# A change to a kernel

A Trainium2 kernel in Tile. Each change is traced through the code before it is run; then its result is given, and at the end why.

## The inputs

The reference program's inputs, by name, type and shape:

~~~text
L0_attn_x: float32 [1, 2048, 512]
L0_attn_Wq: float32 [2048, 512]
L0_attn_Wk: float32 [512, 512]
L0_attn_Wv: float32 [512, 512]
L0_attn_Wo: float32 [512, 2048]
L0_ffn_w_cls: float32 [64, 512]
L0_ffn_bias: float32 [64]
L0_ffn_w_gate_up: float32 [32, 512, 512]
L0_ffn_w_down: float32 [32, 256, 512]
~~~

## The kernel

This version passes the check below.

~~~python
from contextlib import ExitStack
import concourse.bass as bass
import concourse.tile as tile
from concourse import mybir
from concourse.bass import ts
from concourse.masks import make_identity
from concourse._compat import with_exitstack
F32 = mybir.dt.float32
I32 = mybir.dt.int32
BF16 = mybir.dt.bfloat16
AF = mybir.ActivationFunctionType
ALU = mybir.AluOpType
AX = mybir.AxisListType
PSUM = bass.MemoryType.PSUM
DRAM = bass.MemoryType.DRAM
P = 128
S = 2048
D = 512
H = 16
G = 4
R = H // G
HD = 128
SB = 512
NSB = S // SB
NC = SB // P
KD = D // P
E = 32
EZ = 64
TOPK = 8
CAP = 256
Q = 4
NQ = E // Q
SL = P // Q
C2 = SL + P
NCOL = NQ + 2 * E
FI = 256
NU = 10
AHEAD_W = 5
SCALE = 1.5
BIG = 16384.0
NONE = 4096
LISTED = S // P - 2
NS = P * NCOL
XW = D + E
XR = S + P
@with_exitstack
def linattn_moe(
    ctx: ExitStack,
    tc: tile.TileContext,
    x: bass.AP,
    wqT: bass.AP,
    wkT: bass.AP,
    wvT: bass.AP,
    woT: bass.AP,
    wcT: bass.AP,
    bias: bass.AP,
    wgu: bass.AP,
    wdn: bass.AP,
    cosT: bass.AP,
    sinT: bass.AP,
    out: bass.AP,
):
    nc = tc.nc
    dram = ctx.enter_context(tc.tile_pool(name="dram", bufs=1, space=DRAM))
    const = ctx.enter_context(tc.tile_pool(name="const", bufs=1))
    rows = dram.tile([XR, XW], F32, name="rows")
    acc = dram.tile([XR, D], F32, name="acc")
    slots = [dram.tile([NS, 1], I32, name=f"slots{k}") for k in range(TOPK)]
    recip = [[dram.tile([R, SL, P], F32, name=f"recip_{sb}_{g}") for g in range(G)] for sb in range(NSB)]
    ident = const.tile([P, P], F32, name="ident")
    make_identity(nc, ident)
    causal = const.tile([P, P], F32, name="causal")
    nc.gpsimd.memset(causal, 1.0)
    nc.gpsimd.affine_select(
        out=causal, in_=causal, compare_op=ALU.is_ge, fill=0.0, base=0,
        pattern=[[1, P]], channel_multiplier=-1,
    )
    before = const.tile([P, P], F32, name="before")
    nc.gpsimd.memset(before, 1.0)
    nc.gpsimd.affine_select(
        out=before, in_=before, compare_op=ALU.is_gt, fill=0.0, base=0,
        pattern=[[1, P]], channel_multiplier=-1,
    )
    ones = const.tile([P, P], F32, name="ones")
    nc.gpsimd.memset(ones, 1.0)
    pick = const.tile([P, NC, SL], F32, name="pick")
    nc.gpsimd.memset(pick, 0.0)
    for c in range(NC):
        nc.gpsimd.memset(pick[:, c, c : c + 1], 1.0)
    zend = const.tile([P, G], F32, name="zend")
    mhalf = const.tile([P, NC], F32, name="mhalf")
    nc.gpsimd.memset(mhalf, -0.5)
    off_e = const.tile([P, E], F32, name="off_e")
    nc.gpsimd.iota(off_e, pattern=[[-1, NQ], [-SL * NCOL, Q]], base=int(BIG), channel_multiplier=0,
                   allow_small_or_imprecise_dtypes=True)
    off_2 = const.tile([P, E], F32, name="off_2")
    nc.gpsimd.iota(off_2, pattern=[[1 - 2 * Q, NQ], [SL * NCOL - 2, Q]], base=SL * NCOL - NQ,
                   channel_multiplier=0, allow_small_or_imprecise_dtypes=True)
    places = const.tile([P, SL], F32, name="places")
    nc.gpsimd.iota(places, pattern=[[1, SL]], base=0, channel_multiplier=0,
                   allow_small_or_imprecise_dtypes=True)
    tok2 = const.tile([P, S // P, 2], BF16, name="tok2")
    nc.gpsimd.iota(tok2[:, :, 0], pattern=[[0, S // P]], base=0, channel_multiplier=1,
                   allow_small_or_imprecise_dtypes=True)
    nc.gpsimd.iota(tok2[:, :, 1], pattern=[[1, S // P]], base=-NONE // P, channel_multiplier=0,
                   allow_small_or_imprecise_dtypes=True)
    held = const.tile([P, NQ, 2], F32, name="held")
    nc.gpsimd.memset(held, 0.0)
    nobody_f = const.tile([P, NQ], F32, name="nobody_f")
    nc.gpsimd.iota(nobody_f, pattern=[[0, NQ]], base=S, channel_multiplier=1,
                   allow_small_or_imprecise_dtypes=True)
    bits = const.tile([P, E // 2], F32, name="bits")
    nc.gpsimd.memset(bits[:, 0:1], 1.0)
    for i in (1, 2, 4, 8):
        nc.gpsimd.tensor_scalar(bits[:, i : 2 * i], bits[:, :i], float(2 ** i), None, ALU.mult)
    mine = const.tile([P, Q], F32, name="mine")
    nc.gpsimd.memset(mine, 0.0)
    for j in range(Q):
        nc.gpsimd.memset(mine[ts(j, SL), j : j + 1], 1.0)
    tok = const.tile([P, S // P], I32, name="tok")
    nc.gpsimd.iota(tok, pattern=[[P, S // P]], base=0, channel_multiplier=1)
    nobody = const.tile([P, NCOL], I32, name="nobody")
    nc.gpsimd.iota(nobody, pattern=[[0, NCOL]], base=S, channel_multiplier=1)
    selcum = const.tile([P, E], F32, name="selcum")
    nc.gpsimd.memset(selcum, 0.0)
    bias_r = const.tile([P, EZ], F32, name="bias_r")
    wc = const.tile([P, KD, EZ], F32, name="wc")
    idx = const.tile([P, 2 * E], I32, name="idx")
    idx_8b = const.tile([P, TOPK, NQ], I32, name="idx_8b")
    idx_m_f = const.tile([P, NQ], F32, name="idx_m_f")
    ai_last = const.tile([P, TOPK], I32, name="ai_last")
    flags = const.tile([P, 4], I32, name="flags")
    slots_v = [t.rearrange("(p j) o -> p (j o)", p=P) for t in slots]
    units = ctx.enter_context(tc.tile_pool(name="units", bufs=NU))
    weights = {}
    more_units = []
    def load_pair(i):
        home = units if i % 5 < 3 else more_units[0]
        tag = "unit" if home is units else "more"
        for e in (2 * i, 2 * i + 1):
            gu = home.tile([P, KD, 2, FI // P, P], F32, tag=tag, name=f"gu_{e}")
            nc.sync.dma_start(out=gu.rearrange("p k a c f -> p k (a c f)"),
                              in_=wgu[e].rearrange("(k p) f -> p k f", p=P))
            weights[e] = gu
        dn = home.tile([P, 2, FI // P, D], F32, tag=tag, name=f"dn_{i}")
        for j in range(2):
            nc.sync.dma_start(out=dn[:, j], in_=wdn[2 * i + j].rearrange("(k p) f -> p k f", p=P))
            weights[2 * i + j] = weights[2 * i + j], dn[:, j]
    def list_further(ch, ai):
        for k in range(TOPK):
            nc.gpsimd.indirect_dma_start(
                out=slots[k][:, :],
                out_offset=bass.IndirectOffsetOnAxis(ap=ai[:, k : k + 1], axis=0),
                in_=tok[:, ch : ch + 1],
                in_offset=None,
                bounds_check=NS - 1,
                oob_is_err=False,
            )
    with ExitStack() as ph:
        wts = ph.enter_context(tc.tile_pool(name="wts", bufs=1))
        blk = ph.enter_context(tc.tile_pool(name="blk", bufs=2))
        xnp = ph.enter_context(tc.tile_pool(name="xnp", bufs=1))
        qkp = ph.enter_context(tc.tile_pool(name="qkp", bufs=2))
        zp = ph.enter_context(tc.tile_pool(name="zp", bufs=1))
        rdp = ph.enter_context(tc.tile_pool(name="rdp", bufs=NC))
        rowp = ph.enter_context(tc.tile_pool(name="rowp", bufs=NC))
        vap = ph.enter_context(tc.tile_pool(name="vap", bufs=NC))
        otp = ph.enter_context(tc.tile_pool(name="otp", bufs=G))
        stp = ph.enter_context(tc.tile_pool(name="stp", bufs=2))
        tmp = ph.enter_context(tc.tile_pool(name="tmp", bufs=2))
        sml = ph.enter_context(tc.tile_pool(name="sml", bufs=2))
        p_tr = ph.enter_context(tc.tile_pool(name="p_tr", bufs=2, space=PSUM))
        p_pj = ph.enter_context(tc.tile_pool(name="p_pj", bufs=2, space=PSUM))
        p_sc = ph.enter_context(tc.tile_pool(name="p_sc", bufs=1, space=PSUM))
        p_o = ph.enter_context(tc.tile_pool(name="p_o", bufs=2, space=PSUM))
        p_ms = ph.enter_context(tc.tile_pool(name="p_ms", bufs=1, space=PSUM))
        def load_row(ch, use):
            t = rowp.tile([P, D], F32, tag="row", name=f"x{use}_{ch}")
            nc.sync.dma_start(out=t, in_=x[ts(ch, P), :])
            return t
        def load_block(sb):
            xs = [load_row(sb * NC + c, "n") for c in range(NC)]
            if sb == 0:
                first_weights()
            cs = blk.tile([P, SB], F32, tag="cs", name=f"cs_{sb}")
            nc.sync.dma_start(out=cs, in_=cosT[:, ts(sb, SB)])
            sn = blk.tile([P, SB], F32, tag="sn", name=f"sn_{sb}")
            nc.sync.dma_start(out=sn, in_=sinT[:, ts(sb, SB)])
            return xs, cs, sn
        wk = units.tile([P, KD, G * HD], F32, tag="unit", name="wk")
        wv = units.tile([P, KD, G * HD], F32, tag="unit", name="wv")
        wq = [units.tile([P, KD, R * HD], F32, tag="unit", name=f"wq_{g}") for g in range(G)]
        wo = [units.tile([P, R, D], F32, tag="unit", name=f"wo_{g}") for g in range(G)]
        def first_weights():
            nc.sync.dma_start(out=wk, in_=wkT.rearrange("(k p) o -> p k o", p=P))
            nc.sync.dma_start(out=wq[0], in_=wqT[:, ts(0, R * HD)].rearrange("(k p) o -> p k o", p=P))
        blocks = {0: load_block(0)}
        nc.sync.dma_start(out=wv, in_=wvT.rearrange("(k p) o -> p k o", p=P))
        for g in range(1, G):
            nc.sync.dma_start(out=wq[g], in_=wqT[:, ts(g, R * HD)].rearrange("(k p) o -> p k o", p=P))
        for g in range(G):
            nc.sync.dma_start(out=wo[g], in_=woT[ts(g, R * HD), :].rearrange("(h p) o -> p h o", p=P))
        nc.sync.dma_start(out=wc, in_=wcT.rearrange("(k p) o -> p k o", p=P))
        nc.sync.dma_start(out=bias_r, in_=bias.to_broadcast([P, EZ]))
        def rstd_of(var, n, name):
            v = sml.tile([P, n], F32, tag=f"lnv{n}", name=f"lnv_{name}")
            nc.vector.tensor_scalar(v, var, 1e-5, None, ALU.add)
            r = sml.tile([P, n], F32, tag=f"lnr{n}", name=f"lnr_{name}")
            rstd_of.last = nc.gpsimd.tensor_tensor(r, v, mhalf[:, :n], ALU.pow)
            return r
        def norm_block(sb):
            xs, _, _ = blocks[sb]
            mv = sml.tile([P, NC, 2], F32, tag="mv4", name=f"mv_{sb}")
            for c in range(NC):
                st = sml.tile([P, 6], F32, tag="st", name=f"st_{sb}_{c}")
                nc.vector.bn_stats(st, xs[c])
                nc.vector.bn_aggr(mv[:, c, :], st)
            rstd = rstd_of(mv[:, :, 1], NC, f"{sb}")
            xT = xnp.tile([P, KD, SB], F32, tag="xT", name=f"xT_{sb}")
            for c in range(NC):
                xn = xs[c]
                nc.vector.tensor_scalar(
                    xn, xn, mv[:, c, 0:1], rstd[:, c : c + 1], ALU.subtract, ALU.mult
                )
                pt = p_tr.tile([P, KD, P], F32, tag="tr", name=f"pxt_{sb}_{c}")
                for k in range(KD):
                    nc.tensor.transpose(pt[:, k, :], xn[:, ts(k, P)], ident)
                nc.scalar.copy(xT[:, :, ts(c, P)], pt)
            return xT
        def values(sb, c, xT):
            pv = p_pj.tile([P, G, HD], F32, tag="pj", name=f"pv_{sb}_{c}")
            pvf = pv.rearrange("p g d -> p (g d)")
            for k in range(KD):
                nc.tensor.matmul(pvf, lhsT=xT[:, k, ts(c, P)], rhs=wv[:, k, :],
                                 start=(k == 0), stop=(k == KD - 1))
            va = vap.tile([P, G, HD], F32, tag="va", name=f"va_{sb}_{c}")
            nc.scalar.copy(va, pv)
            return va
        def rope_feature(dst, ps, sb, name):
            _, cs, sn = blocks[sb]
            b = tmp.tile([P, SB], F32, tag="rb", name=f"rb_{name}")
            hh = HD // 2
            nc.vector.tensor_tensor(dst, ps, cs, ALU.mult)
            nc.vector.tensor_tensor(b[:hh], ps[hh:], sn[hh:], ALU.mult)
            nc.vector.tensor_tensor(b[hh:], ps[:hh], sn[:hh], ALU.mult)
            nc.vector.tensor_tensor(dst, dst, b, ALU.add)
            nc.vector.tensor_scalar(b, dst, 0.0, None, ALU.min)
            nc.scalar.activation(b, b, AF.Exp)
            nc.vector.scalar_tensor_tensor(dst, dst, 0.0, b, ALU.max, ALU.add)
        def project(sb, g, xT):
            kT = qkp.tile([P, SB], F32, tag="kT", name=f"kT_{sb}_{g}")
            pk = p_pj.tile([P, SB], F32, tag="pj", name=f"pk_{sb}_{g}")
            for k in range(KD):
                nc.tensor.matmul(pk, lhsT=wk[:, k, ts(g, HD)], rhs=xT[:, k, :],
                                 start=(k == 0), stop=(k == KD - 1))
            rope_feature(kT, pk, sb, f"k{sb}_{g}")
            zT = zp.tile([P, SB], F32, tag="zT", name=f"zT_{sb}_{g}")
            nc.vector.tensor_tensor_scan(zT, ones[:, 0:1].to_broadcast([P, SB]), kT,
                                         zend[:, g : g + 1] if sb else 0.0, ALU.mult, ALU.add)
            if sb < NSB - 1:
                nc.scalar.copy(zend[:, g : g + 1], zT[:, SB - 1 :])
            qT = qkp.tile([P, R, SB], F32, tag="qT", name=f"qT_{sb}_{g}")
            for r in range(R):
                pq = p_pj.tile([P, SB], F32, tag="pj", name=f"pq_{sb}_{g}_{r}")
                for k in range(KD):
                    nc.tensor.matmul(pq, lhsT=wq[g][:, k, ts(r, HD)], rhs=xT[:, k, :],
                                     start=(k == 0), stop=(k == KD - 1))
                rope_feature(qT[:, r, :], pq, sb, f"q{sb}_{g}_{r}")
            pd = p_tr.tile([P, P], F32, tag="tr", name=f"pd_{sb}_{g}")
            for c in range(NC):
                cc = ts(c, P)
                qz = tmp.tile([P, R, P], F32, tag="qz", name=f"qz_{sb}_{g}_{c}")
                nc.vector.tensor_tensor(qz, qT[:, :, cc], zT[:, cc].unsqueeze(1).to_broadcast([P, R, P]),
                                        ALU.mult)
                for r in range(R):
                    nc.tensor.matmul(pd[ts(r, SL)], lhsT=pick[:, c, :], rhs=qz[:, r, :],
                                     start=(c == 0), stop=(c == NC - 1))
            rd = sml.tile([P, P], F32, tag="rd", name=f"rd_{sb}_{g}")
            nc.vector.tensor_scalar(rd, pd, 1e-6, None, ALU.add)
            nc.vector.reciprocal(rd, rd)
            nc.sync.dma_start(out=recip[sb][g].rearrange("r m t -> (r m) t"), in_=rd)
            rds = []
            for c in range(NC):
                t = rdp.tile([P, R, P], F32, tag="rds", name=f"rds_{sb}_{g}_{c}")
                nc.sync.dma_start(out=t, in_=recip[sb][g][:, c, :].unsqueeze(0).to_broadcast([P, R, P]))
                rds.append(t)
            return kT, qT, rds
        state = [None] * G
        def attend(sb, g, c, proj, va, oT):
            kT, qT, rds = proj
            n = f"{sb}_{g}_{c}"
            cc = ts(c, P)
            psc = p_sc.tile([P, R, P], F32, tag="sc", name=f"psc_{n}")
            nc.tensor.matmul(psc, lhsT=kT[:, cc], rhs=qT[:, :, cc], start=True, stop=True)
            at = tmp.tile([P, R, P], F32, tag="at", name=f"at_{n}")
            nc.vector.tensor_tensor(at, psc, causal.unsqueeze(1).to_broadcast([P, R, P]), ALU.mult)
            old = state[g]
            po = p_o.tile([P, R, P], F32, tag="o", name=f"po_{n}")
            if old is not None:
                nc.tensor.matmul(po, lhsT=old, rhs=qT[:, :, cc], start=True, stop=False)
            nc.tensor.matmul(po, lhsT=va[:, g, :], rhs=at, start=(old is None), stop=True)
            nc.vector.tensor_tensor(oT[:, :, cc], po, rds[c], ALU.mult)
            if sb < NSB - 1 or c < NC - 1:
                pk = p_tr.tile([P, HD], F32, tag="tr", name=f"pk_{n}")
                nc.tensor.transpose(pk, kT[:, cc], ident)
                kk = tmp.tile([P, HD], F32, tag="kk", name=f"kk_{n}")
                nc.scalar.copy(kk, pk)
                pst = p_ms.tile([P, HD], F32, tag="ms", name=f"pst_{n}")
                nc.tensor.matmul(pst, lhsT=kk, rhs=va[:, g, :], start=True, stop=True)
                new = stp.tile([P, HD], F32, tag=f"st{g}", name=f"state_{n}")
                if old is None:
                    nc.vector.tensor_copy(new, pst)
                else:
                    nc.vector.tensor_tensor(new, pst, old, ALU.add)
                state[g] = new
        def output(sb, c, oTs, between=None):
            ch = sb * NC + c
            x1 = load_row(ch, "1")
            px = p_pj.tile([P, D], F32, tag="pj", name=f"px_{ch}")
            for h in range(H):
                if between is not None and h == H // 2:
                    between()
                nc.tensor.matmul(px, lhsT=oTs[h // R][:, h % R, ts(c, P)], rhs=wo[h // R][:, h % R, :],
                                 start=(h == 0), stop=(h == H - 1))
            nc.vector.tensor_tensor(x1, px, x1, ALU.add)
            nc.scalar.dma_start(out=acc[ts(ch, P), :], in_=x1)
            st = sml.tile([P, 6], F32, tag="st", name=f"st2_{ch}")
            nc.vector.bn_stats(st, x1)
            mv = sml.tile([P, 2], F32, tag="mv", name=f"mv2_{ch}")
            nc.vector.bn_aggr(mv, st)
            rstd = rstd_of(mv[:, 1:2], 1, f"2_{ch}")
            xw = tmp.tile([P, XW], F32, tag="xw", name=f"xw_{ch}")
            nc.vector.tensor_scalar(xw[:, :D], x1, mv[:, 0:1], rstd, ALU.subtract, ALU.mult)
            return xw
        def route(ch, xw):
            pt = p_tr.tile([P, KD, P], F32, tag="tr", name=f"prt_{ch}")
            for k in range(KD):
                nc.tensor.transpose(pt[:, k, :], xw[:, ts(k, P)], ident)
            xrT = tmp.tile([P, KD, P], F32, tag="qz", name=f"xrT_{ch}")
            nc.scalar.copy(xrT, pt)
            pl = p_ms.tile([P, EZ], F32, tag="ms", name=f"pl_{ch}")
            for k in range(KD):
                nc.tensor.matmul(pl, lhsT=xrT[:, k, :], rhs=wc[:, k, :],
                                 start=(k == 0), stop=(k == KD - 1))
            nmx = sml.tile([P, 1], F32, tag="nmx", name=f"nmx_{ch}")
            nc.vector.tensor_reduce(nmx, pl, AX.X, ALU.max, negate=True)
            sc = sml.tile([P, EZ], F32, tag="scr", name=f"scr_{ch}")
            nc.scalar.activation(sc, pl, AF.Exp, bias=nmx)
            sm = sml.tile([P, 1], F32, tag="sm", name=f"sm_{ch}")
            nc.vector.tensor_reduce(sm, sc, AX.X, ALU.add)
            nc.vector.reciprocal(sm, sm)
            nc.vector.tensor_scalar(sc, sc, sm, None, ALU.mult)
            sb_ = sml.tile([P, EZ], F32, tag="sbias", name=f"sbias_{ch}")
            nc.vector.tensor_tensor(sb_, sc, bias_r, ALU.add)
            t8 = sml.tile([P, TOPK], F32, tag="t8", name=f"t8_{ch}")
            nc.vector.max(out=t8, in_=sb_)
            rest = sml.tile([P, EZ], F32, tag="rest", name=f"rest_{ch}")
            nc.vector.match_replace(out=rest, in_to_replace=t8, in_values=sb_, imm_value=-3.0e38)
            sel = sml.tile([P, EZ], F32, tag="sel", name=f"sel_{ch}")
            nc.vector.tensor_tensor(sel, sb_, rest, ALU.not_equal)
            nc.vector.tensor_tensor(sc, sc, sel, ALU.mult)
            ws = sml.tile([P, 1], F32, tag="ws", name=f"ws_{ch}")
            nc.vector.tensor_reduce(ws, sc, AX.X, ALU.add)
            nc.vector.tensor_scalar(ws, ws, 1e-20, None, ALU.add)
            nc.vector.reciprocal(ws, ws)
            nc.vector.tensor_scalar(sc, sc, ws, SCALE, ALU.mult, ALU.mult)
            wz = sml.tile([P, 1], F32, tag="wz", name=f"wz_{ch}")
            nc.vector.tensor_reduce(wz, sc[:, E:], AX.X, ALU.add)
            nc.vector.tensor_scalar(wz, wz, 1.0, None, ALU.add)
            nc.vector.tensor_scalar(xw[:, D:], sc[:, :E], wz, None, ALU.mult)
            nc.scalar.dma_start(out=rows[ts(ch, P), :], in_=xw)
            pp = p_ms.tile([P, E], F32, tag="ms", name=f"pp_{ch}")
            nc.tensor.matmul(pp, lhsT=before, rhs=sel[:, :E], start=True, stop=False)
            nc.tensor.matmul(pp, lhsT=ones, rhs=selcum, start=False, stop=True)
            nc.vector.tensor_tensor(selcum, selcum, sel[:, :E], ALU.add)
            pos = sml.tile([P, E], F32, tag="pos", name=f"pos_{ch}")
            nc.vector.tensor_copy(pos, pp)
            if ch >= LISTED:
                free = sml.tile([P, E], F32, tag="hi", name=f"free_{ch}")
                nc.vector.tensor_scalar(free, sel[:, :E], -float(NONE), float(NONE), ALU.mult, ALU.add)
                nc.vector.tensor_tensor(free, pos, free, ALU.add)
                here = tmp.tile([P, E, SL], BF16, tag="rb", name=f"here_{ch}")
                ph_ = p_ms.tile([P, NQ, 2], F32, tag="ms", name=f"ph_{ch}")
                for i in range(2):
                    es = slice(i * E // 2, (i + 1) * E // 2)
                    nc.vector.tensor_tensor(here[:, es],
                                            free[:, es].unsqueeze(2).to_broadcast([P, E // 2, SL]),
                                            places.unsqueeze(1).to_broadcast([P, E // 2, SL]), ALU.is_equal)
                    for q in range(i * NQ // 2, (i + 1) * NQ // 2):
                        nc.tensor.matmul(ph_[:, q, :],
                                         lhsT=here[:, Q * q : Q * (q + 1), :].rearrange("p e s -> p (e s)"),
                                         rhs=tok2[:, ch, :], start=True, stop=True)
                nc.vector.tensor_tensor(held, held, ph_, ALU.add)
            hi = sml.tile([P, E], F32, tag="hi", name=f"hi_{ch}")
            nc.vector.tensor_scalar(hi, pos, float(C2), float(P * NCOL - 1), ALU.is_ge, ALU.mult)
            mi = sml.tile([P, E], F32, tag="mi", name=f"mi_{ch}")
            nc.vector.scalar_tensor_tensor(mi, pos, float(SL), off_2, ALU.is_ge, ALU.mult)
            ad = sml.tile([P, E], F32, tag="ad", name=f"ad_{ch}")
            nc.vector.scalar_tensor_tensor(ad, pos, -float(NCOL), off_e, ALU.mult, ALU.add)
            nc.vector.tensor_tensor(hi, hi, mi, ALU.add)
            nc.vector.tensor_tensor(ad, ad, hi, ALU.add)
            ok = sml.tile([P, E], F32, tag="ok", name=f"ok_{ch}")
            nc.vector.scalar_tensor_tensor(ok, pos, float(CAP), sel[:, :E], ALU.is_lt, ALU.mult)
            nc.vector.tensor_tensor(ad, ad, ok, ALU.mult)
            a8 = sml.tile([P, TOPK], F32, tag="a8", name=f"a8_{ch}")
            nc.vector.max(out=a8, in_=ad)
            ai = ai_last
            if ch < S // P - 1:
                ai = sml.tile([P, TOPK], I32, tag="ai", name=f"ai_{ch}")
            nc.vector.tensor_scalar(ai, a8, -1.0, BIG, ALU.mult, ALU.add)
            return ch, ai
        def route_and_list(ch, xw):
            list_further(*route(ch, xw))
        xTs = {0: norm_block(0)}
        for t in slots_v:
            nc.gpsimd.dma_start(out=t, in_=nobody)
        zeros = tmp.tile([P, XW], F32, tag="xw", name="zeros")
        nc.gpsimd.memset(zeros, 0.0)
        nc.gpsimd.dma_start(out=rows[S:XR, :], in_=zeros)
        nc.gpsimd.dma_start(out=acc[S:XR, :], in_=zeros[:, :D])
        projs = {(0, 0): project(0, 0, xTs[0])}
        oTs = {}
        waiting = []
        for sb in range(NSB):
            last = sb == NSB - 1
            if not last:
                blocks[sb + 1] = load_block(sb + 1)
            for g in range(G):
                if g == 0:
                    vas = [values(sb, c, xTs[sb]) for c in range(NC)]
                if g + 1 < G:
                    projs[sb, g + 1] = project(sb, g + 1, xTs[sb])
                elif not last:
                    xTs[sb + 1] = norm_block(sb + 1)
                    projs[sb + 1, 0] = project(sb + 1, 0, xTs[sb + 1])
                if last and g == G - 1:
                    for i in range(2):
                        load_pair(i)
                oT = otp.tile([P, R, SB], F32, tag="oT", name=f"oT_{sb}_{g}")
                oTs[sb, g] = oT
                for c in range(NC):
                    attend(sb, g, c, projs[sb, g], vas[c], oT)
                    if g == G - 1:
                        if c != 1 and waiting:
                            route_and_list(*waiting.pop(0))
                        if c >= 1:
                            waiting.append((sb * NC + c - 1,
                                            output(sb, c - 1, [oTs[sb, i] for i in range(G)])))
            listed = []
            if last:
                for k in range(TOPK):
                    nc.sync.dma_start(out=idx_8b[:, k, :], in_=slots_v[k][:, :NQ])
                idx_m = sml.tile([P, NQ], I32, tag="idx_m", name="idx_m", bufs=1)
                nc.vector.tensor_reduce(idx_m, idx_8b.rearrange("p k c -> p c k"), AX.X, ALU.min)
                nc.vector.tensor_copy(idx_m_f, idx_m)
            xw = output(sb, NC - 1, [oTs[sb, i] for i in range(G)],
                        (lambda: listed.append(route(*waiting.pop(0)))) if last else None)
            with tc.issue_after(rstd_of.last.ins):
                for one in listed:
                    list_further(*one)
            while waiting:
                route_and_list(*waiting.pop(0))
            if last:
                route(sb * NC + NC - 1, xw)
            else:
                waiting.append((sb * NC + NC - 1, xw))
        pc = p_ms.tile([P, E], F32, tag="ms", name="pc")
        nc.tensor.matmul(pc, lhsT=ones, rhs=selcum, start=True, stop=True)
        big = sml.tile([P, 2, 2, E // 2], F32, tag="big", name="big")
        for i, n in enumerate((SL, C2)):
            nc.vector.tensor_scalar(big[:, i].rearrange("p a b -> p (a b)"), pc, float(n) + 0.5, None,
                                    ALU.is_ge)
        bigf = big.rearrange("p i a b -> p (i a) b")
        nc.vector.tensor_tensor(bigf, bigf, bits.unsqueeze(1).to_broadcast([P, 4, E // 2]), ALU.mult)
        bsum = sml.tile([P, 4], F32, tag="bsum", name="bsum")
        nc.vector.tensor_reduce(bsum, bigf, AX.X, ALU.add)
        nc.vector.tensor_copy(flags, bsum)
    more_units.append(ctx.enter_context(tc.tile_pool(name="more", bufs=6)))
    xgp = ctx.enter_context(tc.tile_pool(name="xgp", bufs=1))
    xep = ctx.enter_context(tc.tile_pool(name="xep", bufs=2))
    yp = ctx.enter_context(tc.tile_pool(name="yp", bufs=4))
    q_tr = ctx.enter_context(tc.tile_pool(name="q_tr", bufs=2, space=PSUM))
    q_gu = ctx.enter_context(tc.tile_pool(name="q_gu", bufs=2, space=PSUM))
    q_ta = ctx.enter_context(tc.tile_pool(name="q_ta", bufs=2, space=PSUM))
    q_y = ctx.enter_context(tc.tile_pool(name="q_y", bufs=2, space=PSUM))
    NF = FI // P
    M2 = CAP - C2
    EARLY = 3
    FIRST = 2
    AHEAD = Q
    idx8 = xgp.tile([P, TOPK, 2 * E], I32, name="idx8")
    idx_f = xgp.tile([P, NQ], F32, name="idx_f")
    idx_b = xgp.tile([P, NQ], I32, name="idx_b")
    idx_s = xgp.tile([P, NQ], I32, name="idx_s")
    same = xgp.tile([P, NQ, P], F32, name="same")
    _, words = nc.values_load_multi_w_load_instructions(
        flags[0:1, :], min_val=0, max_val=65535,
        skip_runtime_bounds_check_because="a sum of 16 different powers of two below 2^16",
    )
    def more(i, e):
        return (words[2 * i + e // 16] >> (e % 16)) & 1
    xg_b = [xgp.tile([P, XW], F32, name=f"xg_b{i}") for i in range(NQ)]
    xg_o = [xgp.tile([P, XW], F32, name=f"xg_o{i}") for i in range(AHEAD + 1)]
    xg_t = [xgp.tile([P, XW], F32, name=f"xg_t{i}") for i in range(AHEAD + 1)]
    for t in xg_o + xg_t:
        nc.scalar.mul(t, ident[:, 0:1].to_broadcast([P, XW]), 0.0)
    nc.vector.scalar_tensor_tensor(idx_f, held[:, :, 1], float(P), held[:, :, 0], ALU.mult, ALU.add)
    nc.vector.scalar_tensor_tensor(idx_f, idx_f, float(NONE), idx_m_f, ALU.add, ALU.min)
    nc.vector.tensor_copy(idx_b, idx_f)
    def find_same():
        dup = xep.tile([P, NQ], F32, tag="dup", name="dup")
        for i in range(NQ // Q):
            pr = q_tr.tile([P, Q, P], F32, tag="tr", name=f"pr_{i}")
            for j in range(Q):
                q = i * Q + j
                nc.tensor.matmul(pr[:, j, :], lhsT=idx_f[:, q : q + 1].to_broadcast([P, P]), rhs=ident,
                                 start=True, stop=True)
            qs = slice(i * Q, (i + 1) * Q)
            nc.vector.tensor_tensor(same[:, qs, :], pr, idx_f[:, qs].unsqueeze(2).to_broadcast([P, Q, P]),
                                    ALU.is_equal)
            later = yp.tile([P, Q, P], F32, tag="z", name=f"later_{i}", bufs=2)
            nc.vector.tensor_tensor(later, same[:, qs, :], before.unsqueeze(1).to_broadcast([P, Q, P]),
                                    ALU.mult)
            nc.vector.tensor_reduce(dup[:, qs], later, AX.X, ALU.max)
        row = xep.tile([P, NQ], F32, tag="row", name="row")
        nc.vector.tensor_tensor(row, nobody_f, idx_f, ALU.subtract)
        nc.vector.tensor_tensor(row, row, dup, ALU.mult)
        nc.vector.tensor_tensor(row, row, idx_f, ALU.add)
        nc.vector.tensor_copy(idx_s, row)
    def column(e, i):
        return idx[:, 2 * e + i : 2 * e + i + 1]
    def gather(t, i, n):
        return nc.gpsimd.indirect_dma_start(
            out=t,
            out_offset=None,
            in_=rows[:, :],
            in_offset=bass.IndirectOffsetOnAxis(ap=i, axis=0),
            bounds_check=n - 1,
            oob_is_err=False,
        )
    def gather_over(e):
        with tc.If(more(0, e)):
            gather(xg_o[e % (AHEAD + 1)], column(e, 0), S)
            gather(xg_t[e % (AHEAD + 1)], column(e, 1), S)
    def scatter(y, i):
        nc.gpsimd.indirect_dma_start(
            out=acc[:, :],
            out_offset=bass.IndirectOffsetOnAxis(ap=i, axis=0),
            in_=y,
            in_offset=None,
            bounds_check=XR - 1,
            compute_op=ALU.add,
        )
    def transposed(n, xg, xeT, m):
        pt = q_tr.tile([P, KD, P], F32, tag="tr", name=f"pe_{n}")
        for k in range(KD):
            nc.tensor.transpose(pt[:, k, :], xg[:, ts(k, P)], ident)
        nc.vector.tensor_copy(xeT, pt[:, :, :m])
    def group_up(q):
        xg = xg_b[q]
        xeT = xep.tile([P, KD, P], F32, tag="xeT_b", name=f"xeT_b{q}")
        transposed(f"b{q}", xg, xeT, P)
        wg = xep.tile([P, Q], F32, tag="wg", name=f"wg_{q}")
        nc.vector.tensor_tensor(wg, xg[:, D + Q * q : D + Q * (q + 1)], mine, ALU.mult)
        w = xep.tile([P, 1], F32, tag="w", name=f"w_{q}")
        nc.vector.tensor_reduce(w, wg, AX.X, ALU.add)
        acts = []
        for c in range(NF):
            pu = q_gu.tile([P, 2, P], F32, tag="gu", name=f"pu_b{q}_{c}")
            for k in range(KD):
                for j in range(Q):
                    nc.tensor.matmul(pu[ts(j, SL)], lhsT=xeT[:, k, ts(j, SL)],
                                     rhs=weights[Q * q + j][0][:, k, :, c, :],
                                     start=(k == 0), stop=(k == KD - 1))
            act = xep.tile([P, P], F32, tag=f"act_b{c}", name=f"act_b{q}_{c}")
            nc.scalar.activation(act, pu[:, 0, :], AF.Silu)
            nc.vector.scalar_tensor_tensor(act, act, w, pu[:, 1, :], ALU.mult, ALU.mult)
            acts.append(act)
        return acts
    def group_down(q, acts):
        py = q_y.tile([P, D], F32, tag="y", name=f"py_b{q}")
        for c, act in enumerate(acts):
            pa = q_ta.tile([P, P], F32, tag="ta", name=f"pa_{q}_{c}")
            nc.tensor.transpose(pa, act, ident)
            aT = xep.tile([P, P], F32, tag="aT_b", name=f"aT_b{q}_{c}")
            nc.scalar.copy(aT, pa)
            for j in range(Q):
                nc.tensor.matmul(py[ts(j, SL), :], lhsT=aT[:, ts(j, SL)], rhs=weights[Q * q + j][1][:, c, :],
                                 start=(c == 0), stop=(c == NF - 1))
        y = yp.tile([P, D], F32, tag="y", name=f"y_b{q}")
        nc.vector.tensor_copy(y, py)
        ps = q_y.tile([P, D], F32, tag="y", name=f"ps_{q}")
        nc.tensor.matmul(ps, lhsT=same[:, q, :], rhs=y, start=True, stop=True)
        z = yp.tile([P, D], F32, tag="z", name=f"z_{q}", bufs=2)
        if q < NQ - 1:
            nc.scalar.copy(z, ps)
            scatter(z, idx_s[:, q : q + 1])
        else:
            nc.vector.tensor_tensor(z, ps, so_far, ALU.add)
            last = nc.gpsimd.indirect_dma_start(
                out=out,
                out_offset=bass.IndirectOffsetOnAxis(ap=idx_s[:, q : q + 1], axis=0),
                in_=z,
                in_offset=None,
                bounds_check=S - 1,
                oob_is_err=False,
            )
            tc.add_manual_dep(last.ins, copied.ins.name,
                              mybir.DependencyInfo(mybir.DependencyClass.Sync, mybir.DependencyReason.DATA),
                              reason="rows of the output are written after the copy")
    def over(e, parts):
        n = f"{e}_{len(parts)}"
        m = sum(k for _, k in parts)
        xeT = xep.tile([P, KD, P + M2], F32, tag="xeT", name=f"xeT_{n}")
        at = 0
        for i, (xg, k) in enumerate(parts):
            transposed(f"{n}_{i}", xg, xeT[:, :, at : at + k], k)
            at += k
        aTs = []
        for c in range(NF):
            pu = q_gu.tile([P, 2, P + M2], F32, tag="gu", name=f"pu_{n}_{c}")
            for a in range(2):
                for k in range(KD):
                    nc.tensor.matmul(pu[:, a, :m], lhsT=weights[e][0][:, k, a, c, :], rhs=xeT[:, k, :m],
                                     start=(k == 0), stop=(k == KD - 1))
            aT = xep.tile([P, P + M2], F32, tag=f"aT{c}", name=f"aT_{n}_{c}")
            nc.scalar.activation(aT[:, :m], pu[:, 0, :m], AF.Silu)
            nc.vector.tensor_tensor(aT[:, :m], aT[:, :m], pu[:, 1, :m], ALU.mult)
            aTs.append(aT)
        at = 0
        pys = []
        for i, (xg, k) in enumerate(parts):
            pys.append(q_y.tile([P, D], F32, tag="y", name=f"py_{n}_{i}"))
        for c in range(NF):
            at = 0
            for py, (xg, k) in zip(pys, parts):
                nc.tensor.matmul(py[:k, :], lhsT=aTs[c][:, at : at + k], rhs=weights[e][1][:, c, :],
                                 start=(c == 0), stop=(c == NF - 1))
                at += k
        for i, (py, (xg, k)) in enumerate(zip(pys, parts)):
            y = yp.tile([P, D], F32, tag="y", name=f"y_{n}_{i}")
            if i:
                nc.vector.tensor_scalar(y[:k], py[:k], xg[:k, D + e : D + e + 1], None, ALU.mult)
            else:
                nc.scalar.mul(y[:k], py[:k], xg[:k, D + e : D + e + 1])
            scatter(y[:k], column(e, i)[:k])
    for i in range(2, AHEAD_W):
        load_pair(i)
    for q in range(EARLY):
        g = gather(xg_b[q], idx_b[:, q : q + 1], XR)
    with tc.issue_after(g.ins):
        list_further(S // P - 1, ai_last)
        for q in range(EARLY, NQ):
            gather(xg_b[q], idx_b[:, q : q + 1], XR)
    ahead = group_up(0)
    find_same()
    for q in range(FIRST):
        group_down(q, ahead)
        ahead = group_up(q + 1) if q + 1 < FIRST else None
    for k in range(TOPK):
        nc.scalar.dma_start(out=idx8[:, k, :], in_=slots_v[k][:, NQ:])
    nc.vector.tensor_reduce(idx, idx8.rearrange("p k c -> p c k"), AX.X, ALU.min)
    for e in range(AHEAD):
        gather_over(e)
    for q in range(NQ):
        if q < NQ - 1:
            for e in range(Q * q, E if q == NQ - 2 else Q * (q + 1)):
                if e + AHEAD < E:
                    gather_over(e + AHEAD)
                one = xg_o[e % (AHEAD + 1)], P
                two = xg_t[e % (AHEAD + 1)], M2
                with tc.If(more(0, e)):
                    with tc.If(more(1, e)) as cond:
                        over(e, [one, two])
                    with cond.Else():
                        over(e, [one])
        else:
            so_far = xg_o[0][:, :D]
            nc.gpsimd.indirect_dma_start(
                out=so_far,
                out_offset=None,
                in_=acc[:, :],
                in_offset=bass.IndirectOffsetOnAxis(ap=idx_b[:, q : q + 1], axis=0),
                bounds_check=XR - 1,
                oob_is_err=False,
            )
            copied = nc.sync.dma_start(out=out, in_=acc[:S, :])
        if ahead:
            group_down(q, ahead)
        for i in range(2 * q, 2 * q + 2):
            if i + AHEAD_W < E // 2:
                load_pair(i + AHEAD_W)
        if FIRST <= q + 1 < NQ:
            ahead = group_up(q + 1)
def _rope_tables():
    import numpy as np
    inv = np.float32(1.0) / np.power(
        np.float32(10000.0), np.arange(0, HD, 2, dtype=np.float32) / np.float32(HD)
    )
    freqs = np.outer(inv.astype(np.float32), np.arange(S, dtype=np.float32))
    cos, sin = np.cos(freqs), np.sin(freqs)
    return (
        np.ascontiguousarray(np.concatenate([cos, cos], 0), dtype=np.float32),
        np.ascontiguousarray(np.concatenate([sin, -sin], 0), dtype=np.float32),
    )
def kernel(**inputs):
    import numpy as np
    import concourse.bacc as bacc
    from concourse.bass_utils import run_bass_kernel_spmd
    given = {name: np.asarray(a) for name, a in inputs.items()}
    cosT, sinT = _rope_tables()
    arrays = {
        "x": given["L0_attn_x"].reshape(S, D),
        "wqT": given["L0_attn_Wq"].T,
        "wkT": given["L0_attn_Wk"].T,
        "wvT": given["L0_attn_Wv"].T,
        "woT": given["L0_attn_Wo"].T,
        "wcT": given["L0_ffn_w_cls"].T,
        "bias": given["L0_ffn_bias"].reshape(1, EZ),
        "wgu": given["L0_ffn_w_gate_up"],
        "wdn": given["L0_ffn_w_down"],
        "cosT": cosT,
        "sinT": sinT,
    }
    arrays = {f"in_{name}_dram": np.ascontiguousarray(a) for name, a in arrays.items()}
    nc = bacc.Bacc("TRN2", target_bir_lowering=False, num_devices=1)
    args = [
        nc.dram_tensor(name, a.shape, mybir.dt.from_np(a.dtype), kind="ExternalInput").ap()
        for name, a in arrays.items()
    ]
    args.append(nc.dram_tensor("out_0_dram", (S, D), F32, kind="ExternalOutput").ap())
    with tile.TileContext(nc) as tc:
        linattn_moe(tc, *args)
    r = run_bass_kernel_spmd(nc, [arrays], core_ids=[0])
    return r.results[0]["out_0_dram"].reshape(1, S, D)
~~~

## The check

Each version is built for the chip and then run in the instruction-level simulator with its race detector on. The run must end, and the outputs must be finite and agree with the reference within bounds. A version can fail by a data race, a semaphore race, a deadlock, NaN or inf, wrong values, a read of memory that it has not written, or a refusal by the build. The simulator fills memory that was never written with NaN and refuses most reads of bytes that still belong to an earlier tile. Tile gives a tile its slot at its first write; tiles of one tag take their slots in the order in which the code first writes them, while other ready work may be reordered; a deadlock over slots is found when the kernel is built.

## Change 1, to the kernel above

~~~diff
--- before.py
+++ after.py
@@ -19,6 +19,7 @@
 H = 16
 G = 4
 R = H // G
+T = 64
 HD = 128
 SB = 512
 NSB = S // SB
@@ -69,12 +70,7 @@
     recip = [[dram.tile([R, SL, P], F32, name=f"recip_{sb}_{g}") for g in range(G)] for sb in range(NSB)]
     ident = const.tile([P, P], F32, name="ident")
     make_identity(nc, ident)
-    causal = const.tile([P, P], F32, name="causal")
-    nc.gpsimd.memset(causal, 1.0)
-    nc.gpsimd.affine_select(
-        out=causal, in_=causal, compare_op=ALU.is_ge, fill=0.0, base=0,
-        pattern=[[1, P]], channel_multiplier=-1,
-    )
+    causal = const.tile([P, T], F32, name="causal")
     before = const.tile([P, P], F32, name="before")
     nc.gpsimd.memset(before, 1.0)
     nc.gpsimd.affine_select(
@@ -162,17 +158,17 @@
         xnp = ph.enter_context(tc.tile_pool(name="xnp", bufs=1))
         qkp = ph.enter_context(tc.tile_pool(name="qkp", bufs=2))
         zp = ph.enter_context(tc.tile_pool(name="zp", bufs=1))
-        rdp = ph.enter_context(tc.tile_pool(name="rdp", bufs=NC))
+        rdp = ph.enter_context(tc.tile_pool(name="rdp", bufs=NC - 1))
         rowp = ph.enter_context(tc.tile_pool(name="rowp", bufs=NC))
         vap = ph.enter_context(tc.tile_pool(name="vap", bufs=NC))
         otp = ph.enter_context(tc.tile_pool(name="otp", bufs=G))
         stp = ph.enter_context(tc.tile_pool(name="stp", bufs=2))
         tmp = ph.enter_context(tc.tile_pool(name="tmp", bufs=2))
         sml = ph.enter_context(tc.tile_pool(name="sml", bufs=2))
-        p_tr = ph.enter_context(tc.tile_pool(name="p_tr", bufs=2, space=PSUM))
+        p_tr = ph.enter_context(tc.tile_pool(name="p_tr", bufs=1, space=PSUM))
         p_pj = ph.enter_context(tc.tile_pool(name="p_pj", bufs=2, space=PSUM))
-        p_sc = ph.enter_context(tc.tile_pool(name="p_sc", bufs=1, space=PSUM))
-        p_o = ph.enter_context(tc.tile_pool(name="p_o", bufs=2, space=PSUM))
+        p_sc = ph.enter_context(tc.tile_pool(name="p_sc", bufs=2, space=PSUM))
+        p_o = ph.enter_context(tc.tile_pool(name="p_o", bufs=1, space=PSUM))
         p_ms = ph.enter_context(tc.tile_pool(name="p_ms", bufs=1, space=PSUM))
         def load_row(ch, use):
             t = rowp.tile([P, D], F32, tag="row", name=f"x{use}_{ch}")
@@ -194,6 +190,14 @@
         def first_weights():
             nc.sync.dma_start(out=wk, in_=wkT.rearrange("(k p) o -> p k o", p=P))
             nc.sync.dma_start(out=wq[0], in_=wqT[:, ts(0, R * HD)].rearrange("(k p) o -> p k o", p=P))
+        upto = tmp.tile([P, P], F32, tag="qz", name="upto")
+        nc.gpsimd.memset(upto, 1.0)
+        nc.gpsimd.affine_select(
+            out=upto, in_=upto, compare_op=ALU.is_ge, fill=0.0, base=0,
+            pattern=[[1, P]], channel_multiplier=-1,
+        )
+        for a in range(P // T):
+            nc.gpsimd.tensor_copy(causal[ts(a, T)], upto[ts(a, T), ts(a, T)])
         blocks = {0: load_block(0)}
         nc.sync.dma_start(out=wv, in_=wvT.rearrange("(k p) o -> p k o", p=P))
         for g in range(1, G):
@@ -266,7 +270,7 @@
                     nc.tensor.matmul(pq, lhsT=wq[g][:, k, ts(r, HD)], rhs=xT[:, k, :],
                                      start=(k == 0), stop=(k == KD - 1))
                 rope_feature(qT[:, r, :], pq, sb, f"q{sb}_{g}_{r}")
-            pd = p_tr.tile([P, P], F32, tag="tr", name=f"pd_{sb}_{g}")
+            pd = p_ms.tile([P, P], F32, tag="ms", name=f"pd_{sb}_{g}")
             for c in range(NC):
                 cc = ts(c, P)
                 qz = tmp.tile([P, R, P], F32, tag="qz", name=f"qz_{sb}_{g}_{c}")
@@ -275,7 +279,7 @@
                 for r in range(R):
                     nc.tensor.matmul(pd[ts(r, SL)], lhsT=pick[:, c, :], rhs=qz[:, r, :],
                                      start=(c == 0), stop=(c == NC - 1))
-            rd = sml.tile([P, P], F32, tag="rd", name=f"rd_{sb}_{g}")
+            rd = sml.tile([P, P], F32, tag="rd", name=f"rd_{sb}_{g}", bufs=1)
             nc.vector.tensor_scalar(rd, pd, 1e-6, None, ALU.add)
             nc.vector.reciprocal(rd, rd)
             nc.sync.dma_start(out=recip[sb][g].rearrange("r m t -> (r m) t"), in_=rd)
@@ -284,35 +288,50 @@
                 t = rdp.tile([P, R, P], F32, tag="rds", name=f"rds_{sb}_{g}_{c}")
                 nc.sync.dma_start(out=t, in_=recip[sb][g][:, c, :].unsqueeze(0).to_broadcast([P, R, P]))
                 rds.append(t)
-            return kT, qT, rds
+            pk = p_tr.tile([P, NC, HD], F32, tag="tr", name=f"pk_{sb}_{g}")
+            for c in range(NC):
+                nc.tensor.transpose(pk[:, c, :], kT[:, ts(c, P)], ident)
+            kk = tmp.tile([P, NC, HD], F32, tag="kk", name=f"kk_{sb}_{g}", bufs=1)
+            nc.scalar.copy(kk, pk)
+            return kT, qT, rds, kk
         state = [None] * G
         def attend(sb, g, c, proj, va, oT):
-            kT, qT, rds = proj
+            kT, qT, rds, kk = proj
             n = f"{sb}_{g}_{c}"
             cc = ts(c, P)
-            psc = p_sc.tile([P, R, P], F32, tag="sc", name=f"psc_{n}")
-            nc.tensor.matmul(psc, lhsT=kT[:, cc], rhs=qT[:, :, cc], start=True, stop=True)
-            at = tmp.tile([P, R, P], F32, tag="at", name=f"at_{n}")
-            nc.vector.tensor_tensor(at, psc, causal.unsqueeze(1).to_broadcast([P, R, P]), ALU.mult)
+            halves = range(P // T)
+            half = [slice(c * P + a * T, c * P + (a + 1) * T) for a in halves]
             old = state[g]
-            po = p_o.tile([P, R, P], F32, tag="o", name=f"po_{n}")
-            if old is not None:
-                nc.tensor.matmul(po, lhsT=old, rhs=qT[:, :, cc], start=True, stop=False)
-            nc.tensor.matmul(po, lhsT=va[:, g, :], rhs=at, start=(old is None), stop=True)
-            nc.vector.tensor_tensor(oT[:, :, cc], po, rds[c], ALU.mult)
-            if sb < NSB - 1 or c < NC - 1:
-                pk = p_tr.tile([P, HD], F32, tag="tr", name=f"pk_{n}")
-                nc.tensor.transpose(pk, kT[:, cc], ident)
-                kk = tmp.tile([P, HD], F32, tag="kk", name=f"kk_{n}")
-                nc.scalar.copy(kk, pk)
-                pst = p_ms.tile([P, HD], F32, tag="ms", name=f"pst_{n}")
-                nc.tensor.matmul(pst, lhsT=kk, rhs=va[:, g, :], start=True, stop=True)
-                new = stp.tile([P, HD], F32, tag=f"st{g}", name=f"state_{n}")
-                if old is None:
-                    nc.vector.tensor_copy(new, pst)
-                else:
-                    nc.vector.tensor_tensor(new, pst, old, ALU.add)
-                state[g] = new
+            psk = p_sc.tile([P, R * T + 2 * HD], F32, tag="sc", name=f"psk_{n}")
+            psc = psk[:, : R * T].rearrange("p (r t) -> p r t", r=R)
+            pst = psk[:, R * T :].rearrange("p (a d) -> p a d", a=2)
+            for a in halves:
+                nc.tensor.matmul(psc[ts(a, T)], lhsT=kT[:, half[a]], rhs=qT[:, :, half[a]],
+                                 start=True, stop=True)
+            n_new = 2 if sb < NSB - 1 or c < NC - 1 else 1
+            for a in range(n_new):
+                to = slice(0, (a + 1) * T)
+                nc.tensor.matmul(pst[:, a], lhsT=kk[to, c], rhs=va[to, g, :], start=True, stop=True)
+            new = stp.tile([P, 2, HD], F32, tag=f"st{g}", name=f"state_{n}")
+            if old is None:
+                nc.vector.tensor_copy(new, pst)
+            else:
+                nc.vector.tensor_tensor(new[:, :n_new], pst[:, :n_new],
+                                        old[:, 1:].to_broadcast([P, n_new, HD]), ALU.add)
+            state[g] = new
+            at = tmp.tile([P, R, T], F32, tag="at", name=f"at_{n}")
+            nc.vector.tensor_tensor(at, psc, causal.unsqueeze(1).to_broadcast([P, R, T]), ALU.mult)
+            pos = []
+            for a in halves:
+                po = p_o.tile([P, R, T], F32, tag=f"o{a}", name=f"po_{n}_{a}")
+                before_half = (old[:, 1] if old is not None else None, new[:, 0])[a]
+                if before_half is not None:
+                    nc.tensor.matmul(po, lhsT=before_half, rhs=qT[:, :, half[a]], start=True, stop=False)
+                pos.append((po, before_half is None))
+            for a, (po, first) in enumerate(pos):
+                nc.tensor.matmul(po, lhsT=va[ts(a, T), g, :], rhs=at[ts(a, T)], start=first, stop=True)
+            for a, (po, first) in enumerate(pos):
+                nc.vector.tensor_tensor(oT[:, :, half[a]], po, rds[c][:, :, ts(a, T)], ALU.mult)
         def output(sb, c, oTs, between=None):
             ch = sb * NC + c
             x1 = load_row(ch, "1")
~~~

### Trace

1. Hunks in order.
- `T = 64` is added.
- `causal` becomes `[P, T]`, and its memset and select are removed.
- `rdp` bufs goes 4→3, `p_tr` 2→1, `p_sc` 1→2, `p_o` 2→1.
- New `upto` (tag "qz"); two GpSimd copies fill `causal`.
- `pd` moves to `p_ms`, tag "ms".
- `rd` gets bufs=1.
- `project` transposes all of kT into `pk` (tag "tr") and copies it to `kk` `[P,4,128]`, tag "kk", bufs=1.
- `attend` is rewritten in two halves: `psk`, state `[P,2,HD]`, `at` `[P,R,T]`, tags "o0" and "o1".

2. PSUM banks. `p_tr` has 1 (`pk` is 4·128·4 = 2048 B). `p_pj` has 2. `p_sc` has 2, since `psk` is (256+256)·4 = 2048 B. `p_o` has two tags × 1 = 2, and `p_ms` has 1. The total is 8, which fits.

3. SBUF change per partition.
- `causal`: −256 B.
- `rds`: −2048 B.
- `rd`: −512 B.
- `kk`: 2×512 → 1×2048, so +1024 B.
- `at`: 2×2048 → 2×1024, so −2048 B.
- State: 4 tags × 2 × 512 more, so +4096 B.
- The net is +256 B. The growth is small and the sum is skipped.

4. `causal`. Before the change `causal[p,j] = 1` for j ≥ p, and `upto` gets the same pattern. Rows 0–63 take `upto[0:64,0:64]` and rows 64–127 take `upto[64:128,64:128]`, each a 64×64 triangle. Both copies stay on their own partitions, and GpSimd touches SBUF only. All 128×64 elements are written before `attend`. `upto` is released after the copies, ahead of the first `qz`.

5. `psk` contents. `psc[ts(a,T)]` has K=128 and M=64, with its output starting at partition 0 or 64. Together the two matmuls cover every partition of columns 0–255. `pst[:,0]` uses rows 0–63 of `kk` and `va`, and `pst[:,1]` uses rows 0–127. Every matmul here has `start=True, stop=True`, so clearing the bits loses no partial sum. With `old is None` (sb=0, c=0) `n_new` is 2, so `tensor_copy(new, pst)` reads only written columns. On the last chunk `n_new` is 1, and only `new[:,0]` is written and read.

6. `po` groups. Each half has its own tag and so its own bank. The `start=True` on "o1" therefore cannot clear the open group on "o0". The arithmetic holds: half 0 uses `old[:,1]`, and half 1 uses `new[:,0]`, which is old plus keys 0–63. A remaining question is whether differently tiled writes into one bank collide. Examples are `pst[:,0]` (K=64) beside full-K matmuls, and `va[64:128]` accumulating onto `po` after a K=128 matmul. The Trainium skill, "PSUM — Partial Sum Buffer", says writes from different row tiles into one bank need software synchronisation. This is a possible conflict at run time, left open.

7. Does `kk` with one slot block? The main loop writes `projs[sb, g + 1] = project(...)` before the `attend` loop of g, so two projections are live.
- `kk_0_0` takes the only slot.
- `nc.scalar.copy(kk, pk)` for `kk_0_1` must wait for its release.
- That release comes after the last reader, `matmul(pst[:, a], lhsT=kk[to, c], ...)` in `attend(0,0,3)`.
- Meanwhile `pk_0_1` holds the only "tr" slot.

This is a deadlock only if attend(0,0,·) needs something held behind that copy.

8. What attend(0,0,c) needs.
- `vas`: "pj" and "va", all written before project(0,1).
- "sc", "at", "o0", "o1" and "st0": no `project` tile shares these tags.
- `oT_0_0`: "oT", 4 slots, free.
- `rds_0_0_c`.

The rewritten `attend` takes neither "tr" nor "ms". Other ready work may be reordered, so the attends can go ahead of the blocked copy.

9. `rds` with 3 slots. `rds_0_0_0..2` take the three slots. `rds_0_0_3` waits for the release of `rds_0_0_0`, whose readers are the final multiplies of attend(0,0,0), and those need nothing later. `rds_0_1_0..2` follow in tag order as the c=1,2,3 attends finish. `rd` with one slot is released after its DMA to `recip`, which waits on no `rds`. For g=0,1,2 of sb=0 the chain unwinds.

10. Trip g=3, sb=0. The code order is `norm_block(1)`, `project(1,0)`, then the attends with `route` and `output`.
- "tr" order: `pk_0_3`, `pxt_1_0..3`, `pk_1_0`, then `prt_0`.
- `pk_0_3` frees once `kk_0_2` is released by attend(0,2,3).
- `pk_1_0` holds "tr" until `kk_1_0` is written, which needs attend(0,3,3)'s `pst` matmuls.
- Does attend(0,3,3) depend on `route`? Its tags are "sc", "st3", "at", "o*" and "rds", and `oT_0_3` was first written at c=0. The writer of `oT_0_3` needed the fourth "oT" slot, which is free at sb=0.

So attend(0,3,3) completes, `kk_1_0` is written, "tr" frees and `prt_0` proceeds.

11. Middle trip, sb=1, g=0. `oT_1_0` needs `oT_0_0` released by `output(0,3)`.
- `output(0,c)` needs "row", "pj", "st", "mv" and "xw" (2 slots).
- `xw_0` and `xw_1` hold both "xw" slots, and `xw_2` needs route(0), which step 10 frees.
- `xw_3` needs route(1), written after `output(0,3)` in the `while waiting` loop, and it needs only earlier tiles.
- `xw_3` stays waiting until sb=1, g=3, c=0, as in the unchanged code.
- The `px` matmuls that release `oT_0_0` need only "pj", and `px_3` precedes `pv_1_*` in tag order.

No cycle appears here.

12. Trip sb=1, g=3. `prt_3` follows `pk_2_0` in "tr" order, and `pk_2_0` waits for attend(1,3,3), which needs `oT_1_3` (freed by `px_3`) and `rds_1_3_3`. For "ms", `pd_2_0` precedes `pl_3`, and it needs `qz_2_0_*`, which precede `xrT_3` in "qz". It is released by the add into `rd_2_0`, which needs only the previous `recip` DMA. Tag "rb" `here` tiles appear only for ch ≥ 14. This closes as well.

13. Last trip, sb=3, g=3. No further `project` is written. `pk_3_3` waits on attend(3,2,3), and the routes follow. `load_pair(0..1)` uses "unit" slots as before. `issue_after(rstd_of.last.ins)` binds only the scatters of `list_further`. `state_3_g_3` needs `state_3_g_1` released, which happens after attend c=2 reads it.

14. Weighing. The shrunken `kk`, "tr", `rds` and `rd` unwind by the rule that ready work is reordered, so no slot cycle is certain. Coverage, values and bank count close. The open item is step 6, where TensorE matmuls of differing row ranges write one bank. In `psk` the ranges (0–127, 0–63, 0–127) all share rows 0–63. In "o1" the ranges 0–127 and 64–127 overlap too, and "o0" and "o1", which take the disjoint row halves back to back, sit in separate banks through `tag=f"o{a}"`. That line closes the riskiest new access. The forecast is a pass, with deadlock and bank conflict as the residual risks.

Verdict before the run: it passes the check (chance of passing: 62 in 100).

### Result

The version passed the check.

## Why change 1 passed

A near version failed with a data race:

~~~text
PsumBankConflict: PSUM bank conflict (core 0): PE WRITE(po_0_0_0_561) and the earlier PE WRITE(po_0_0_0_561) both use PSUM bank 5, partitions 0-31, and nothing orders them: the earlier instruction is PE instruction #104 and engine PE is only synchronized with PE instructions through #101. PSUM collision: two Tensor Engine matmuls from different row tiles (stationary operands at SBUF partitions 0 and 64, tiling mode 64x128) write the same PSUM bank quadrant (partitions 0-127 and 0-127) without ordering. The PE array runs different row tiles of one tiling mode concurrently; on trn2 this is NRT error 1004 (PSUM_COLLISION) at 4 or more fp32 columns per matmul and silently wrong sums at 1-2 colum [cut]
~~~

From that version to this one (the hunks that bear on the fault; 3 others are left out):

~~~diff
--- before.py
+++ after.py
@@ -290,31 +289,28 @@
                 nc.sync.dma_start(out=t, in_=recip[sb][g][:, c, :].unsqueeze(0).to_broadcast([P, R, P]))
                 rds.append(t)
-            return kT, qT, rds
+            pk = p_tr.tile([P, NC, HD], F32, tag="tr", name=f"pk_{sb}_{g}")
+            for c in range(NC):
+                nc.tensor.transpose(pk[:, c, :], kT[:, ts(c, P)], ident)
+            kk = tmp.tile([P, NC, HD], F32, tag="kk", name=f"kk_{sb}_{g}", bufs=1)
+            nc.scalar.copy(kk, pk)
+            return kT, qT, rds, kk
         state = [None] * G
         def attend(sb, g, c, proj, va, oT):
-            kT, qT, rds = proj
+            kT, qT, rds, kk = proj
             n = f"{sb}_{g}_{c}"
             cc = ts(c, P)
             halves = range(P // T)
             half = [slice(c * P + a * T, c * P + (a + 1) * T) for a in halves]
-            psk = p_sc.tile([P, (R * T + HD)], F32, tag="sc", name=f"psk_{n}")
+            old = state[g]
+            psk = p_sc.tile([P, R * T + 2 * HD], F32, tag="sc", name=f"psk_{n}")
             psc = psk[:, : R * T].rearrange("p (r t) -> p r t", r=R)
+            pst = psk[:, R * T :].rearrange("p (a d) -> p a d", a=2)
             for a in halves:
                 nc.tensor.matmul(psc[ts(a, T)], lhsT=kT[:, half[a]], rhs=qT[:, :, half[a]],
                                  start=True, stop=True)
-            nc.tensor.transpose(psk[:, R * T :], kT[:, cc], ident)
-            at = tmp.tile([P, R, T], F32, tag="at", name=f"at_{n}")
-            nc.vector.tensor_tensor(at, psc, causal.unsqueeze(1).to_broadcast([P, R, T]), ALU.mult)
-            kk = tmp.tile([P, HD], F32, tag="kk", name=f"kk_{n}")
-            nc.scalar.copy(kk, psk[:, R * T :])
-            po = p_o.tile([P, P // T, R, T], F32, tag="o", name=f"po_{n}")
-            old = state[g]
-            if old is not None:
-                nc.tensor.matmul(po[:, 0], lhsT=old[:, 1], rhs=qT[:, :, half[0]], start=True, stop=False)
             n_new = 2 if sb < NSB - 1 or c < NC - 1 else 1
-            pst = p_st.tile([P, 2, HD], F32, tag="pst", name=f"pst_{n}")
             for a in range(n_new):
                 to = slice(0, (a + 1) * T)
-                nc.tensor.matmul(pst[:, a], lhsT=kk[to], rhs=va[to, g, :], start=True, stop=True)
+                nc.tensor.matmul(pst[:, a], lhsT=kk[to, c], rhs=va[to, g, :], start=True, stop=True)
             new = stp.tile([P, 2, HD], F32, tag=f"st{g}", name=f"state_{n}")
             if old is None:
@@ -324,10 +320,17 @@
                                         old[:, 1:].to_broadcast([P, n_new, HD]), ALU.add)
             state[g] = new
-            nc.tensor.matmul(po[:, 1], lhsT=new[:, 0], rhs=qT[:, :, half[1]], start=(old is None), stop=False)
+            at = tmp.tile([P, R, T], F32, tag="at", name=f"at_{n}")
+            nc.vector.tensor_tensor(at, psc, causal.unsqueeze(1).to_broadcast([P, R, T]), ALU.mult)
+            pos = []
             for a in halves:
-                nc.tensor.matmul(po[:, a], lhsT=va[ts(a, T), g, :], rhs=at[ts(a, T)],
-                                 start=False, stop=(a == 1))
-            nc.vector.tensor_tensor(oT[:, :, cc].rearrange("p r (a t) -> p a r t", a=P // T), po,
-                                    rds[c].rearrange("p r (a t) -> p a r t", a=P // T), ALU.mult)
+                po = p_o.tile([P, R, T], F32, tag=f"o{a}", name=f"po_{n}_{a}")
+                before_half = (old[:, 1] if old is not None else None, new[:, 0])[a]
+                if before_half is not None:
+                    nc.tensor.matmul(po, lhsT=before_half, rhs=qT[:, :, half[a]], start=True, stop=False)
+                pos.append((po, before_half is None))
+            for a, (po, first) in enumerate(pos):
+                nc.tensor.matmul(po, lhsT=va[ts(a, T), g, :], rhs=at[ts(a, T)], start=first, stop=True)
+            for a, (po, first) in enumerate(pos):
+                nc.vector.tensor_tensor(oT[:, :, half[a]], po, rds[c][:, :, ts(a, T)], ALU.mult)
         def output(sb, c, oTs, between=None):
             ch = sb * NC + c
~~~

The weak point is the pair `matmul(po, lhsT=va[ts(a, T), g, :], rhs=at[ts(a, T)], ...)` for a = 0, 1. The stationary operands start at partitions 0 and 64 with K = 64, so these are two row tiles, and each writes all 128 output partitions.

The deciding rule comes from the message and from the Trainium skill, "PSUM — Partial Sum Buffer", which agree. TensorE writes from different row tiles of one tiling mode into one bank quadrant are not ordered by the queue and collide. At 4 or more fp32 columns that is error 1004, and each matmul here writes 4·64 = 256 columns.

The near version had one tile, `p_o.tile([P, P // T, R, T], F32, tag="o", ...)`, which is 2·256·4 = 2048 B, one bank. Both matmuls wrote `po[:, a]` in it. That matches the message: `po_0_0_0_561` twice, operands at partitions 0 and 64, tiling mode 64x128.

The same two matmuls remain in the passing version. What protects them is `tag=f"o{a}"`, which gives each half its own live tile and bank. Of these two matmuls, "o0" sees only the one with its row tile at 0, and "o1" only the one at 64. In `psk` the only K = 64 matmul is `pst[:, 0]`, at partition 0. On the chip this version is not run.

The trace in hindsight. The forecast was right. Step 14 decided it by naming `tag=f"o{a}"` as the line that separates the two row halves.

Step 11 is false in "route(1), written after `output(0,3)` in the `while waiting` loop". route(1) is written at c=3, before `output(0,2)`, and that loop writes route(2). The conclusion of no cycle stands.

Step 14 cleared `psk` and "o1" because the row ranges overlap, which was a guess. The message and the skill page's measurement report the conflict for different row tiles of one tiling mode; neither says that overlapping row ranges of different modes are safe.

The pass settles the slot doubts of steps 7–13. It settles the mixed K=64 and K=128 writes of step 6 for the simulator only.

To carry over. When a change splits the contraction into 64-row halves whose `lhsT` starts at partitions 0 and 64, check that the two matmuls write different PSUM banks, or that a wait or an explicit drain orders them; unordered writes of one tiling mode to column slices that share a bank quadrant collide.
